# A change to a kernel

A Trainium2 kernel in raw Bass. Each change is traced through the code before it is run; then its result is given, and at the end why.

## The inputs

From the reference program:

~~~python
kernel_name = 'mk_gnn_preln_d1_gnn_r8_8e445e'
_drawn_inputs = setup_inputs
def setup_inputs(seed: int=0):
    np.random.seed(seed)
    _w = jnp.asarray
    def _rec_inputs():
        import jax
        import jax.numpy as jnp
        _gk = jax.random.key(seed)
        x = -0.000202 + 1 * jax.random.normal(jax.random.fold_in(_gk, 1), (12500, 64), jnp.float32)
        src = jax.random.randint(jax.random.fold_in(_gk, 2), (400000,), 0, 12500, jnp.int32)
        dst = jnp.minimum((12500 * jax.random.uniform(jax.random.fold_in(_gk, 3), (400000,)) ** 2.0).astype(jnp.int32), 99999)
        _o = jnp.argsort(dst, stable=True)
        src = src[_o]
        dst = dst[_o]
        edge_weight1 = -0.000414295 + 0.999828 * jax.random.normal(jax.random.fold_in(_gk, 12), (400000, 1), jnp.float32)
        return (x, src, dst, edge_weight1)
    x, src, dst, edge_weight1 = _rec_inputs()
    def _L0_gnn_setup():
        import jax, jax.numpy as jnp
        import numpy as np
        N_NODES = 12500
        N_EDGES = 200000
        IN_FEATS = 64
        OUT_FEATS = 64
        EDGE_FEATS = 1
        key = jax.random.key(seed)
        ks = jax.random.split(key, 6)
        h = jax.random.normal(ks[0], (N_NODES, IN_FEATS), dtype=jnp.float32)
        e = jax.random.normal(ks[1], (N_EDGES, EDGE_FEATS), dtype=jnp.float32)
        src = jax.random.randint(ks[2], (N_EDGES,), 0, N_NODES, dtype=jnp.int32)
        dst = jax.random.randint(ks[3], (N_EDGES,), 0, N_NODES, dtype=jnp.int32)
        cat_dim = 2 * IN_FEATS + EDGE_FEATS
        W1 = jax.random.normal(ks[4], (cat_dim, OUT_FEATS), dtype=jnp.float32) / np.sqrt(cat_dim)
        b1 = jnp.zeros((OUT_FEATS,), dtype=jnp.float32)
        W2 = jax.random.normal(ks[5], (OUT_FEATS, OUT_FEATS), dtype=jnp.float32) / np.sqrt(OUT_FEATS)
        b2 = jnp.zeros((OUT_FEATS,), dtype=jnp.float32)
        return {'h': h, 'e': e, 'src': src, 'dst': dst, 'W1': W1, 'b1': b1, 'W2': W2, 'b2': b2}
    _L0_gnn_all = _L0_gnn_setup()
    _L0_gnn_in = {k: v for k, v in _L0_gnn_all.items() if k in ('W1', 'b1', 'W2', 'b2')}
    del _L0_gnn_all
    return {'x': x, 'src': src, 'dst': dst, 'edge_weight1': edge_weight1, 'L0_gnn_W1': _L0_gnn_in['W1'], 'L0_gnn_b1': _L0_gnn_in['b1'], 'L0_gnn_W2': _L0_gnn_in['W2'], 'L0_gnn_b2': _L0_gnn_in['b2']}
def setup_inputs(seed=0):
    import zlib
    import numpy as np
    out = dict(_drawn_inputs(seed))
    spreads = {'L0_gnn_b1': (0.0, 0.1), 'L0_gnn_b2': (0.0, 0.1)}
    factors = {'edge_weight1': 4.986}
    for name, (base, spread) in spreads.items():
        noise = np.random.default_rng([zlib.crc32(name.encode()), seed]).standard_normal(out[name].shape)
        drawn = base * np.exp(spread * noise) if base else spread * noise
        out[name] = jnp.asarray(drawn.astype(out[name].dtype))
    for name, factor in factors.items():
        out[name] = (out[name] * factor).astype(out[name].dtype)
    return out
~~~

## The kernel

This version passes the check below. Parts that the changes do not touch are left out, as marked.

~~~python
import concourse.bass as bass
from concourse import mybir
from contextlib import ExitStack
def preln_gnn_layer(nc, x, src_cols, dst_cols, edge_cols, dst_flat, w1, b1, w2, b2, consts, out,
                    NODES, EDGES):
    fp32, bf16, i32 = mybir.dt.float32, mybir.dt.bfloat16, mybir.dt.int32
    ALU, ACT, AX = mybir.AluOpType, mybir.ActivationFunctionType, mybir.AxisListType
    ds = bass.ds
    P = 128
    F = 64
    TILES = EDGES // P
    WINDOWS = -(-NODES // P)
    TAIL = NODES - (WINDOWS - 1) * P
    EXTRA = WINDOWS - 1
    VISITS = TILES + EXTRA
    G = 6
    SLOTS = 3
    BATCHES = VISITS // G
    TURNS = BATCHES // SLOTS
    assert TILES * P == EDGES and BATCHES * G == VISITS and TURNS * SLOTS == BATCHES
    TILE_TURNS = TILES // (SLOTS * G)
    assert TILE_TURNS * SLOTS * G + G <= TILES and EXTRA < TILE_TURNS - 1
    COLS = VISITS + G
    GROUP = 8
    GROUPS = -(-WINDOWS // GROUP)
    EPS = 1e-5
    FAR = float(1 << 20)
    CHECK_P = 125
    CHECK_N = EDGES // CHECK_P
    assert CHECK_P * CHECK_N == EDGES and WINDOWS % 2 == 0
    SORT_SLOTS = 5
    SORT_TURNS = TILES // SORT_SLOTS
    assert SORT_SLOTS * SORT_TURNS == TILES
    def group_windows(g):
        return min(GROUP, WINDOWS - g * GROUP)
    a_table = nc.dram_tensor("a_table", (WINDOWS * P, F), fp32).ap()
    sorted_src = nc.dram_tensor("sorted_src", (EDGES, 1), i32).ap()
    sorted_dst = nc.dram_tensor("sorted_dst", (EDGES, 1), i32).ap()
    sorted_edge = nc.dram_tensor("sorted_edge", (EDGES, 1), fp32).ap()
    a_rows = a_table.rearrange("(w p) f -> p w f", p=P)
    with ExitStack() as ctx:
        def sb(name, shape, dt):
            return ctx.enter_context(nc.sbuf_tensor(name, shape, dt))
        def pb(name, shape, dt):
            return ctx.enter_context(nc.psum_tensor(name, shape, dt))
        def sem(name):
            return ctx.enter_context(nc.semaphore(name))
        cst = sb("cst", [P, 3 * P + 1], fp32)
        ident = cst[:, 0:P]
        iota = cst[:, P:2 * P]
        before = cst[:, 2 * P:3 * P]
        next_first = cst[:, 3 * P:3 * P + 1]
        ones = sb("ones", [P, P], fp32)
        ident_bf = sb("ident_bf", [P, P], bf16)
        eps_col = sb("eps_col", [P, 1], fp32)
        w1a = sb("w1a", [P, P], fp32)
        w1b = sb("w1b", [P, P], fp32)
        w2d = sb("w2d", [P, P], fp32)
        we_rows = sb("we_rows", [P, F], fp32)
        b1_rows = sb("b1_rows", [P, F], fp32)
        b2_rows = sb("b2_rows", [P, F], fp32)
        node_buf = sb("node_buf", [P, WINDOWS * (F + 1)], fp32)
        x_sb = node_buf[:, 0:WINDOWS * F].rearrange("p (w f) -> p w f", f=F)
        ends = sb("ends", [P, 2 * COLS], i32)
        dst_sb = ends[:, 0:COLS]
        src_sb = ends[:, COLS:2 * COLS]
        x_again = ends[:, 0:WINDOWS * F].bitcast(fp32).rearrange("p (w f) -> p w f", f=F)
        EARLY = COLS // (GROUP * F) * GROUP
        edge_sb = sb("edge_sb", [P, COLS], fp32)
        base_sb = sb("base_sb", [P, COLS], i32)
        rel_sb = base_sb[:, :].bitcast(fp32)
        win_row = sb("win_row", [1, G + COLS], i32)
        acc = [sb("acc", [P, WINDOWS, F + 1], fp32)[:, :, :], node_buf[:, :].rearrange("p (w f) -> p w f", f=F + 1)]
        b_table = sb("b_table", [P, WINDOWS, 3, F], bf16)
        stat = sb("stat", [P, 5, WINDOWS], fp32)
        viol = sb("viol", [P, 1], fp32)
# ... lines 77 to 83 left out
        loop_buf = sb("loop_buf", [P, 3, SLOTS * G * F], fp32)
        ew, pre, rest = (loop_buf[:, n, :].rearrange("p (s g f) -> p s g f", s=SLOTS, g=G) for n in range(3))
        a_stage = a_edge[:, :, :, :].rearrange("p s g f -> p (s g f)")[:, 0:2 * GROUP * F].rearrange("p (s n) -> p s n", s=2)
        square = loop_buf[:, 0, 0:2 * GROUP * F].rearrange("p (s n) -> p s n", s=2)
        b_rest = loop_buf[:, 1:3, :].rearrange("p a n -> p (a n)")[:, 0:3 * GROUP * F].rearrange("p (s n) -> p s n", s=3)
# ... lines 89 to 93 left out
        check_a = acc[0].rearrange("p w f -> p (w f)")[0:CHECK_P, 0:CHECK_N + 1].bitcast(i32)
        check_b = b_table[:, :, :, :].rearrange("p w s f -> p (w s f)").bitcast(fp32)[0:CHECK_P, 0:CHECK_N]
        h_t = x_sb[:, :, :].rearrange("p w f -> p (w f)").rearrange("p (k n) -> p k n", n=P)
        sums = b_table[:, :, :, :].rearrange("p w s f -> p (w s f)").bitcast(fp32)[:, 0:WINDOWS * F]
        less = b_table[:, :, :, :].rearrange("p w s f -> p (w s f)").bitcast(fp32)
        bank = [pb(f"bank{i}", [P, 512], fp32) for i in range(7)]
# ... lines 100 to 102 left out
        s_cst = sem("s_cst")
        s_setup = sem("s_setup")
        s_x = [sem(f"s_x{i}") for i in range(2)]
        s_x_again = sem("s_x_again")
        s_flat = sem("s_flat")
        s_src = sem("s_src")
        s_dst = sem("s_dst")
        s_edge = sem("s_edge")
        s_base = sem("s_base")
        s_viol = sem("s_viol")
        s_violsum = sem("s_violsum")
        s_flag = sem("s_flag")
        s_ln = sem("s_ln")
        s_sq = sem("s_sq")
        s_std = sem("s_std")
        s_h = sem("s_h")
        s_ht_ps = sem("s_ht_ps")
        s_ht = sem("s_ht")
        s_a_ps = sem("s_a_ps")
        s_a_sb = sem("s_a_sb")
        s_a_out = [sem(f"s_a_out{i}") for i in range(2)]
        s_b_ps = sem("s_b_ps")
        s_bfull = sem("s_bfull")
        s_bhi = sem("s_bhi")
        s_brest = sem("s_brest")
        s_bmid = sem("s_bmid")
        s_blo = sem("s_blo")
        s_prep = sem("s_prep")
# ... lines 131 to 133 left out
        s_tables = sem("s_tables")
# ... lines 135 to 149 left out
        s_acc = sem("s_acc")
# ... lines 151 to 197 left out
        def vector_sort(dve):
# ... lines 199 to 210 left out
            STEPS = 7
# ... lines 212 to 251 left out
        def load_windows(eng, regs, first):
            eng.reg_load(regs, win_row[0:1, ds(first, G)])
            return [eng.snap(r, min_val=0, max_val=WINDOWS - 1) for r in regs]
        def a_table_done(eng):
            for i in range(2):
                eng.wait_ge(s_a_out[i], 16 * len(range(i, GROUPS, 2)))
        block = ctx.enter_context(nc.Block())
        @block.sync
        def _(sp):
            sp.dma_start(cst[:, :], consts).then_inc(s_cst, 16)
            full = x[0:(WINDOWS - 1) * P, :].rearrange("(w p) f -> p w f", p=P)
            for g in range(GROUPS):
                n = group_windows(g)
                if g >= 2:
                    sp.wait_ge(s_x[g % 2], 16 * (g // 2))
                if g == GROUPS - 1:
                    sp.wait_ge(s_setup, 1)
                    if n > 1:
                        sp.dma_start(x_sb[:, g * GROUP:WINDOWS - 1, :], full[:, g * GROUP:WINDOWS - 1, :]).then_inc(s_x[g % 2], 16)
                    sp.dma_start(x_sb[0:TAIL, WINDOWS - 1, :], x[(WINDOWS - 1) * P:NODES, :]).then_inc(s_x[g % 2], 16)
                else:
                    sp.dma_start(x_sb[:, g * GROUP:g * GROUP + n, :], full[:, g * GROUP:g * GROUP + n, :]).then_inc(s_x[g % 2], 16)
            for g in range(GROUPS):
                n = group_windows(g)
                sp.wait_ge(s_a_sb, g + 1)
                sp.dma_start(a_rows[:, g * GROUP:g * GROUP + n, :],
                             a_stage[:, g % 2, 0:n * F].rearrange("p (w f) -> p w f", f=F)).then_inc(s_a_out[g % 2], 16)
            sp.wait_ge(s_tables, 1)
            def load_indices(turn, slot):
                sp.dma_start(idx[:, slot, :], src_sb[:, ds((turn * SLOTS + slot) * G, G)]).then_inc(s_idx[slot], 16)
            def load_turn(turn):
                for slot in range(SLOTS):
                    sp.wait_ge(s_gather[slot], turn * (16 * G))
                    load_indices(turn, slot)
            for slot in range(SLOTS):
# ... lines 287 to 306 left out
            for g in range(GROUPS):
# ... lines 308 to 314 left out
                if last:
                    sp.dma_start(out[(WINDOWS - 1) * P:NODES, :], x_again[0:TAIL, WINDOWS - 1, :]).then_inc(s_out, 16)
            sp.wait_ge(s_out, 16 * (GROUPS + 1))
        @block.scalar
        def _(act):
            act.wait_ge(s_setup, 1)
            for k in range(2):
                act.dma_start(w1a[k * F:(k + 1) * F, k * F:(k + 1) * F], w1[0:F, :]).then_inc(s_cst, 16)
                act.dma_start(w1b[k * F:(k + 1) * F, k * F:(k + 1) * F], w1[F:2 * F, :]).then_inc(s_cst, 16)
                act.dma_start(w2d[k * F:(k + 1) * F, k * F:(k + 1) * F], w2).then_inc(s_cst, 16)
            act.dma_start(we_rows[:, :], w1[2 * F:2 * F + 1, :].partition_broadcast(P) if False else w1[2 * F:2 * F + 1, :].to_broadcast([P, F])).then_inc(s_cst, 16)
            act.dma_start(b1_rows[:, :], b1.unsqueeze(0).to_broadcast([P, F])).then_inc(s_cst, 16)
            act.dma_start(b2_rows[:, :], b2.unsqueeze(0).to_broadcast([P, F])).then_inc(s_cst, 16)
            rows = dst_flat.rearrange("(p n) -> p n", p=CHECK_P)
            act.dma_start(check_a[:, 0:CHECK_N], rows).then_inc(s_flat, 16)
            with nc.allow_non_contiguous_dma("one value a row"):
                act.dma_start(check_a[0:CHECK_P - 1, CHECK_N:CHECK_N + 1], rows[1:CHECK_P, 0:1]).then_inc(s_flat, 16)
            act.dma_start(base_sb[:, 0:TILES], dst_cols[0:1, :].to_broadcast([P, TILES])).then_inc(s_base, 16)
            act.dma_start(dst_sb[:, 0:TILES], dst_cols).then_inc(s_dst, 16)
            act.dma_start(src_sb[:, 0:TILES], src_cols).then_inc(s_src, 16)
            act.dma_start(edge_sb[:, 0:TILES], edge_cols).then_inc(s_edge, 16)
            for g in range(GROUPS):
                n = group_windows(g)
                w = slice(g * GROUP, g * GROUP + n)
                act.wait_ge(s_ln, 3 * g + 2 if False else 5 * g + 3)
                if g >= 2:
                    act.wait_ge(s_ln, 5 * (g - 2) + 4)
                nc.scalar.activation(square[:, g % 2, 0:n * F], x_sb[:, w, :].rearrange("p w f -> p (w f)"), ACT.Square).then_inc(s_sq, 1)
                act.wait_ge(s_ln, 5 * g + 4)
                nc.scalar.activation(stat[:, 3, w], stat[:, 2, w], ACT.Sqrt, bias=eps_col[:, :], scale=1.0 / F).then_inc(s_std, 1)
            for g in range(GROUPS):
                n = group_windows(g)
                act.wait_ge(s_ht_ps, g + 1)
                nc.scalar.copy(h_t[:, g * 4:g * 4 + n // 2, :].rearrange("p k n -> p (k n)"), bank[g % 2][:, 0:n * F]).then_inc(s_ht, 1)
                act.wait_ge(s_a_ps, g + 1)
                if g >= 2:
                    act.wait_ge(s_a_out[g % 2], 16 * (g // 2))
                nc.scalar.copy(a_stage[:, g % 2, 0:n * F], bank[2 + g % 2][:, 0:n * F]).then_inc(s_a_sb, 1)
            for g in range(GROUPS):
                n = group_windows(g)
                w = slice(g * GROUP, g * GROUP + n)
                act.wait_ge(s_bfull, g + 1)
                nc.scalar.copy(b_table[:, w, 0, :], b_rest[:, 0, 0:n * F].rearrange("p (w f) -> p w f", f=F)).then_inc(s_bhi, 1)
                act.wait_ge(s_brest, g + 1)
                nc.scalar.copy(b_table[:, w, 1, :], b_rest[:, 1, 0:n * F].rearrange("p (w f) -> p w f", f=F)).then_inc(s_bmid, 1)
            def one_hot_out(batch, slot):
                act.wait_ge(s_t, batch + 1)
                nc.scalar.copy(onehot_t[:, slot, :, :], bank_t[slot]).then_inc(s_oht, 1)
            act.wait_ge(s_tables, 1)
            one_hot_out(0, 0)
            with act.Fori(0, TURNS) as turn:
                for slot in range(SLOTS):
                    batch = turn * SLOTS + slot
                    act.wait_ge(s_pre, batch + 1)
                    nc.scalar.activation(r_hi[:, slot, :, 0:F], pre[:, slot, :, :], ACT.Relu).then_inc(s_hi, 1)
                    act.wait_ge(s_rest, batch + 1)
                    nc.scalar.copy(r_mid[:, slot, :, :], rest[:, slot, :, :]).then_inc(s_mid, 1)
                    one_hot_out(batch + 1, (slot + 1) % SLOTS)
            for g in range(GROUPS):
                n = group_windows(g)
                act.wait_ge(s_ft_ps, g + 1)
                nc.scalar.copy(sums[:, g * GROUP * F:(g * GROUP + n) * F], bank[g % 2][:, 0:n * F]).then_inc(s_ft, 1)
        @block.gpsimd
        def _(pool):
            pool.wait_ge(s_flag, 1)
            unsorted = pool.value_load(flag[0:1, 0:1], min_val=0, max_val=1)
            with pool.If(unsorted):
                pool_sort(pool)
            a_table_done(pool)
            used = pool.alloc_register("used")
            pool.reg_mov(used, 1)
            def gather(turn, slot, first):
                pool.wait_ge(s_idx[slot], (turn + 1) * 16)
                if not first:
                    pool.wait_ge(s_u, used)
                    pool.reg_alu(used, used, 1, ALU.add)
                for v in range(G):
                    pool.indirect_dma_start(a_edge[:, slot, v, :], None, a_table,
                                            bass.IndirectOffsetOnAxis(idx[:, slot, v:v + 1], 0)).then_inc(s_gather[slot], 16)
            for slot in range(SLOTS):
                gather(0, slot, True)
            with pool.Fori(1, TURNS) as turn:
                for slot in range(SLOTS):
                    gather(turn, slot, False)
            pool.wait_ge(s_acc, G * (BATCHES + 1) + 2)
            for g in range(GROUPS):
                n = group_windows(g)
                w = slice(g * GROUP, g * GROUP + n)
                nc.gpsimd.tensor_tensor(sums[:, g * GROUP * F:(g * GROUP + n) * F].rearrange("p (w f) -> p w f", f=F), acc[0][:, w, 0:F], acc[1][:, w, 0:F], ALU.add).then_inc(s_sums, 1)
        @block.vector
        def _(dve):
            nc.vector.memset(w1a[:, :], 0.0)
            nc.vector.memset(w1b[:, :], 0.0)
            nc.vector.memset(w2d[:, :], 0.0)
            nc.vector.memset(x_sb[F:P, WINDOWS - 1, :], 0.0)
            nc.vector.memset(check_a[96:CHECK_P, CHECK_N:CHECK_N + 1], NODES)
            nc.vector.memset(eps_col[:, :], EPS)
            nc.vector.memset(ones[:, :], 1.0).then_inc(s_setup, 1)
            dve.wait_ge(s_cst, 16 * 10)
            nc.vector.tensor_copy(ident_bf[:, :], ident).then_inc(s_setup, 1)
            for g in range(GROUPS):
                n = group_windows(g)
                w = slice(g * GROUP, g * GROUP + n)
                many = [P, n, F]
                dve.wait_ge(s_x[g % 2], 16 * (g // 2 + 1) if g < GROUPS - 1 else 16 * (g // 2 + 1 + (n > 1)))
                nc.vector.tensor_reduce(stat[:, 0, w], x_sb[:, w, :], AX.X, ALU.add).then_inc(s_ln, 1)
                dve.wait_ge(s_ln, 5 * g + 1)
                nc.vector.tensor_scalar(stat[:, 1, w], stat[:, 0, w], 1.0 / F, None, ALU.mult).then_inc(s_ln, 1)
                dve.wait_ge(s_ln, 5 * g + 2)
                nc.vector.tensor_tensor(x_sb[:, w, :], x_sb[:, w, :], stat[:, 1, w].unsqueeze(2).to_broadcast(many), ALU.subtract).then_inc(s_ln, 1)
                dve.wait_ge(s_sq, g + 1)
                nc.vector.tensor_reduce(stat[:, 2, w], square[:, g % 2, 0:n * F].rearrange("p (w f) -> p w f", f=F), AX.X, ALU.add).then_inc(s_ln, 1)
                dve.wait_ge(s_std, g + 1)
                nc.vector.reciprocal(stat[:, 4, w], stat[:, 3, w]).then_inc(s_ln, 1)
                dve.wait_ge(s_ln, 5 * g + 5)
                nc.vector.scalar_tensor_tensor(x_sb[:, w, :], x_sb[:, w, :], 0.0, stat[:, 4, w].unsqueeze(2).to_broadcast(many),
                                               ALU.max, ALU.mult).then_inc(s_h, 1)
            dve.wait_ge(s_flat, 32)
            nc.vector.tensor_tensor(check_b, check_a[:, 0:CHECK_N], check_a[:, 1:CHECK_N + 1], ALU.is_gt).then_inc(s_viol, 1)
            nc.vector.memset(viol[:, :], 0.0).then_inc(s_viol, 1)
            dve.wait_ge(s_viol, 2)
            nc.vector.tensor_reduce(viol[0:CHECK_P, :], check_b, AX.X, ALU.max).then_inc(s_viol, 1)
            dve.wait_ge(s_violsum, 1)
            nc.vector.tensor_scalar(flag[0:1, 0:1], bank[4][0:1, 0:1], 1.0, None, ALU.min).then_inc(s_flag, 1)
            dve.wait_ge(s_base, 16)
            dve.wait_ge(s_dst, 16)
            dve.wait_ge(s_src, 16)
            dve.wait_ge(s_edge, 16)
            dve.wait_ge(s_flag, 1)
            unsorted = dve.value_load(flag[0:1, 0:1], min_val=0, max_val=1)
            with dve.If(unsorted):
                vector_sort(dve)
            nc.vector.memset(win_row[:, :], 0).then_inc(s_prep, 1)
            dve.wait_ge(s_prep, 1)
            nc.vector.tensor_scalar(win_row[0:1, G:G + TILES], base_sb[0:1, 0:TILES], 7, None, ALU.arith_shift_right).then_inc(s_prep, 1)
            nc.vector.tensor_copy(win_row[0:1, G + TILES:G + VISITS], iota[0:1, 1:WINDOWS]).then_inc(s_prep, 1)
            nc.vector.tensor_scalar(check_b[0:EXTRA, 0:TILES], base_sb[0:EXTRA, 0:TILES], next_first[0:EXTRA, :], 0.0,
                                    ALU.is_lt, ALU.add, accum_out=counts[0:EXTRA, :]).then_inc(s_prep, 1)
            dve.wait_ge(s_prep, 4)
            nc.vector.tensor_scalar(diag[0:EXTRA, :], ident[0:EXTRA, 0:EXTRA], counts[0:EXTRA, :], None, ALU.mult).then_inc(s_count, 1)
            nc.vector.tensor_scalar(base_sb[:, 0:TILES], base_sb[:, 0:TILES], -P, None, ALU.bitwise_and).then_inc(s_prep, 1)
            dve.wait_ge(s_prep, 5)
            nc.vector.tensor_tensor(rel_sb[:, 0:TILES], dst_sb[:, 0:TILES], base_sb[:, 0:TILES], ALU.subtract).then_inc(s_prep, 1)
            nc.vector.memset(rel_sb[:, VISITS:COLS], -1.0)
            nc.vector.memset(edge_sb[:, VISITS:COLS], 0.0)
            dve.wait_ge(s_count_ps, 1)
            tiles_before = bank[5][:, 0:EXTRA]
            nc.vector.tensor_scalar(extra_tile[0:1, :], bank[5][0:1, 0:EXTRA], -1.0, 0.0, ALU.add, ALU.max).then_inc(s_extra, 1)
            nc.vector.tensor_scalar(extra_base[:, :], tiles_before, 0.0, FAR, ALU.is_equal, ALU.mult).then_inc(s_prep, 1)
            dve.wait_ge(s_prep, 7)
            nc.vector.scalar_tensor_tensor(extra_base[:, :], iota[:, 1:WINDOWS], float(P), extra_base[:, :], ALU.mult, ALU.add).then_inc(s_prep, 1)
            for g in range(GROUPS):
                n = group_windows(g)
                w = slice(g * GROUP, g * GROUP + n)
                c = slice(0, n * F)
                dve.wait_ge(s_b_ps, g + 1)
                if g >= 1:
                    dve.wait_ge(s_bmid, g)
                nc.vector.tensor_tensor(b_rest[:, 0, c].rearrange("p (w f) -> p w f", f=F),
                                        bank[g % 2][:, c].rearrange("p (w f) -> p w f", f=F),
                                        b1_rows[:, :].unsqueeze(1).to_broadcast([P, n, F]), ALU.add).then_inc(s_bfull, 1)
                dve.wait_ge(s_bhi, g + 1)
                nc.vector.tensor_tensor(b_rest[:, 1, c].rearrange("p (w f) -> p w f", f=F),
                                        b_rest[:, 0, c].rearrange("p (w f) -> p w f", f=F), b_table[:, w, 0, :], ALU.subtract).then_inc(s_brest, 1)
                dve.wait_ge(s_bmid, g + 1)
                nc.vector.tensor_tensor(b_table[:, w, 2, :], b_rest[:, 1, c].rearrange("p (w f) -> p w f", f=F),
                                        b_table[:, w, 1, :], ALU.subtract).then_inc(s_blo, 1)
            nc.vector.memset(acc[0], 0.0).then_inc(s_acc, 1)
            nc.vector.memset(acc[1], 0.0).then_inc(s_acc, 1)
            nc.vector.memset(bank_seg, 0.0).then_inc(s_seg, 1)
            nc.vector.memset(r_hi[:, :, :, F:F + 1], 1.0).then_inc(s_tables, 1)
            window_regs = [dve.alloc_register(f"dve_window{v}") for v in range(G)]
            def one_hots(batch, slot):
                nc.vector.tensor_tensor(onehot[:, slot, :, :], rel_sb[:, ds(batch * G, G)].unsqueeze(2).to_broadcast([P, G, P]),
                                        iota.unsqueeze(1).to_broadcast([P, G, P]), ALU.is_equal).then_inc(s_oh, 1)
            def edge_terms(batch, slot):
                nc.vector.tensor_tensor(ew[:, slot, :, :], edge_sb[:, ds(batch * G, G)].unsqueeze(2).to_broadcast([P, G, F]),
                                        we_rows[:, :].unsqueeze(1).to_broadcast([P, G, F]), ALU.mult).then_inc(s_ew, 1)
# ... lines 493 to 530 left out
            for g in range(GROUPS):
# ... lines 532 to 543 left out
                dve.wait_ge(s_fx, 2 * g + 2)
                nc.vector.tensor_tensor(x_again[:, w, :], x_again[:, w, :], edge_bias, ALU.add).then_inc(s_fx, 1)
                dve.wait_ge(s_fx, 2 * g + 3)
                dve.wait_ge(s_f_ps, g + 1)
                nc.vector.tensor_tensor(x_again[:, w, :], x_again[:, w, :], bank[2 + g % 2][:, 0:n * F].rearrange("p (w f) -> p w f", f=F), ALU.add).then_inc(s_fin, 1)
        @block.tensor
        def _(pe):
            pe.wait_ge(s_setup, 2)
            for g in range(GROUPS):
                n = group_windows(g)
                pe.wait_ge(s_h, g + 1)
                if g >= 2:
                    pe.wait_ge(s_ht, g - 1)
                for k in range(n // 2):
                    w = g * GROUP + 2 * k
                    last = nc.tensor.transpose(bank[g % 2][:, k * P:(k + 1) * P], x_sb[:, w:w + 2, :].rearrange("p w f -> p (w f)"), ident)
                last.then_inc(s_ht_ps, 1)
                pe.wait_ge(s_ht, g + 1)
                if g >= 2:
                    pe.wait_ge(s_a_sb, g - 1)
                for k in range(n // 2):
                    last = nc.tensor.matmul(bank[2 + g % 2][:, k * P:(k + 1) * P], h_t[:, g * 4 + k, :], w1a[:, :], start=True, stop=True)
                last.then_inc(s_a_ps, 1)
            pe.wait_ge(s_viol, 3)
            nc.tensor.matmul(bank[4][:, 0:1], ones[:, :], viol[:, :], start=True, stop=True).then_inc(s_violsum, 1)
# ... lines 569 to 572 left out
            pe.wait_ge(s_count, 1)
            nc.tensor.matmul(bank[5][:, 0:EXTRA], ones[0:EXTRA, :], diag[0:EXTRA, :], start=True, stop=True).then_inc(s_count_ps, 1)
            for g in range(GROUPS):
                n = group_windows(g)
# ... lines 577 to 582 left out
            def transposes(batch, slot):
                pe.wait_ge(s_oh, batch + 1)
                for v in range(G):
                    last = nc.tensor.transpose(bank_t[slot][:, v, :], onehot[:, slot, v, :], ident_bf[:, :])
                last.then_inc(s_t, 1)
# ... lines 588 to 628 left out
def kernel(x, src, dst, edge_weight1, L0_gnn_W1, L0_gnn_b1, L0_gnn_W2, L0_gnn_b2):
# ... lines 630 to 633 left out
    P = 128
# ... lines 635 to 637 left out
    consts = np.concatenate([
        np.eye(P, dtype=np.float32),
        np.tile(np.arange(P, dtype=np.float32), (P, 1)),
# ... lines 641 to 650 left out
    args = [nc.dram_tensor(n, a.shape, mb.dt.from_np(a.dtype), kind="ExternalInput").ap() for n, a in arrays.items()]
    out = nc.dram_tensor("out", (nodes, feats), mb.dt.float32, kind="ExternalOutput").ap()
# ... lines 653 to 656 left out
~~~

## The check

Each version is built for the chip and then run in the instruction-level simulator with its race detector on. The run must end, and the outputs must be finite and agree with the reference within bounds. A version can fail by a data race, a semaphore race, a deadlock, NaN or inf, wrong values, a read of memory that it has not written, or a refusal by the build. The simulator fills memory that was never written with NaN and refuses most reads of bytes that still belong to an earlier tile. The race detector takes semaphore waits and drains, with what follows from them, as order. Queue order serves between TensorE's matmuls and transposes, except in the row-tile case below; on another engine it does not order a compute instruction's write after an earlier compute instruction's read, whatever the distance. It also counts as data races, when nothing orders them, two engines on one PSUM bank and 32-partition quadrant, reads included; two matmuls from different row tiles of one tiling mode into one bank and quadrant; and two Pool instructions in which different Q7 cores both read or both write the same 16 partitions, the cores being counted from each operand's start partition. A wait on an engine's compute instruction covers its earlier compute instructions. Most reads of SBUF or PSUM bytes last written under another tensor's name are refused, padding included.

## Change 1, to the kernel above

~~~diff
--- before.py
+++ after.py
@@ -28,6 +28,9 @@
     CHECK_P = 125
     CHECK_N = EDGES // CHECK_P
     assert CHECK_P * CHECK_N == EDGES and WINDOWS % 2 == 0
+    CHECK_PIECES = 5
+    PIECE = CHECK_N // CHECK_PIECES
+    assert PIECE * CHECK_PIECES == CHECK_N
     SORT_SLOTS = 5
     SORT_TURNS = TILES // SORT_SLOTS
     assert SORT_SLOTS * SORT_TURNS == TILES
@@ -73,7 +76,8 @@
         acc = [sb("acc", [P, WINDOWS, F + 1], fp32)[:, :, :], node_buf[:, :].rearrange("p (w f) -> p w f", f=F + 1)]
         b_table = sb("b_table", [P, WINDOWS, 3, F], bf16)
         stat = sb("stat", [P, 5, WINDOWS], fp32)
-        viol = sb("viol", [P, 1], fp32)
+        viol = sb("viol", [P, CHECK_PIECES + 2], fp32)
+        zero_col = sb("zero_col", [P, 1], fp32)
         flag = sb("flag", [1, 1], i32)
         counts = sb("counts", [P, 1], fp32)
         diag = sb("diag", [P, EXTRA], fp32)
@@ -85,7 +89,7 @@
         ew, pre, rest = (loop_buf[:, n, :].rearrange("p (s g f) -> p s g f", s=SLOTS, g=G) for n in range(3))
         a_stage = a_edge[:, :, :, :].rearrange("p s g f -> p (s g f)")[:, 0:2 * GROUP * F].rearrange("p (s n) -> p s n", s=2)
         square = loop_buf[:, 0, 0:2 * GROUP * F].rearrange("p (s n) -> p s n", s=2)
-        b_rest = loop_buf[:, 1:3, :].rearrange("p a n -> p (a n)")[:, 0:3 * GROUP * F].rearrange("p (s n) -> p s n", s=3)
+        b_rest = loop_buf[:, 1:3, :].rearrange("p a n -> p (a n)")[:, 0:4 * GROUP * F].rearrange("p (s n) -> p s n", s=4)
         onehot = sb("onehot", [P, SLOTS, G, P], bf16)
         onehot_t = sb("onehot_t", [P, SLOTS, G, P], bf16)
         r_hi = sb("r_hi", [P, SLOTS, G, F + 1], bf16)
@@ -101,19 +105,26 @@
         bank_b = [bank[3 + s][:, 0:G * F].rearrange("p (g f) -> p g f", g=G) for s in range(3)]
         bank_seg = bank[6][:, 0:G * (F + 1)].rearrange("p (g f) -> p g f", g=G)
         s_cst = sem("s_cst")
+        s_w = sem("s_w")
         s_setup = sem("s_setup")
-        s_x = [sem(f"s_x{i}") for i in range(2)]
+        s_x = [sem(f"s_x{i}") for i in range(GROUPS)]
         s_x_again = sem("s_x_again")
         s_flat = sem("s_flat")
         s_src = sem("s_src")
         s_dst = sem("s_dst")
         s_edge = sem("s_edge")
         s_base = sem("s_base")
+        s_diff = sem("s_diff")
         s_viol = sem("s_viol")
+        s_ordered = sem("s_ordered")
         s_violsum = sem("s_violsum")
         s_flag = sem("s_flag")
-        s_ln = sem("s_ln")
+        s_sum = sem("s_sum")
+        s_mean = sem("s_mean")
+        s_xc = sem("s_xc")
         s_sq = sem("s_sq")
+        s_var = sem("s_var")
+        s_inv = sem("s_inv")
         s_std = sem("s_std")
         s_h = sem("s_h")
         s_ht_ps = sem("s_ht_ps")
@@ -262,21 +273,26 @@
             full = x[0:(WINDOWS - 1) * P, :].rearrange("(w p) f -> p w f", p=P)
             for g in range(GROUPS):
                 n = group_windows(g)
-                if g >= 2:
-                    sp.wait_ge(s_x[g % 2], 16 * (g // 2))
                 if g == GROUPS - 1:
                     sp.wait_ge(s_setup, 1)
-                    if n > 1:
-                        sp.dma_start(x_sb[:, g * GROUP:WINDOWS - 1, :], full[:, g * GROUP:WINDOWS - 1, :]).then_inc(s_x[g % 2], 16)
-                    sp.dma_start(x_sb[0:TAIL, WINDOWS - 1, :], x[(WINDOWS - 1) * P:NODES, :]).then_inc(s_x[g % 2], 16)
+                    sp.dma_start(x_sb[:, g * GROUP:WINDOWS - 1, :], full[:, g * GROUP:WINDOWS - 1, :]).then_inc(s_x[g], 16)
+                    sp.dma_start(x_sb[0:TAIL, WINDOWS - 1, :], x[(WINDOWS - 1) * P:NODES, :]).then_inc(s_x[g], 16)
                 else:
-                    sp.dma_start(x_sb[:, g * GROUP:g * GROUP + n, :], full[:, g * GROUP:g * GROUP + n, :]).then_inc(s_x[g % 2], 16)
+                    sp.dma_start(x_sb[:, g * GROUP:g * GROUP + n, :], full[:, g * GROUP:g * GROUP + n, :]).then_inc(s_x[g], 16)
+            rows = dst_flat.rearrange("(p n) -> p n", p=CHECK_P)
+            sp.dma_start(check_a[:, 0:CHECK_N], rows).then_inc(s_flat, 16)
+            with nc.allow_non_contiguous_dma("one value a row"):
+                sp.dma_start(check_a[0:CHECK_P - 1, CHECK_N:CHECK_N + 1], rows[1:CHECK_P, 0:1]).then_inc(s_flat, 16)
+            sp.dma_start(base_sb[:, 0:TILES], dst_cols[0:1, :].to_broadcast([P, TILES])).then_inc(s_base, 16)
+            sp.dma_start(src_sb[:, 0:TILES], src_cols).then_inc(s_src, 16)
+            sp.dma_start(dst_sb[:, 0:TILES], dst_cols).then_inc(s_dst, 16)
+            sp.dma_start(edge_sb[:, 0:TILES], edge_cols).then_inc(s_edge, 16)
             for g in range(GROUPS):
                 n = group_windows(g)
                 sp.wait_ge(s_a_sb, g + 1)
                 sp.dma_start(a_rows[:, g * GROUP:g * GROUP + n, :],
                              a_stage[:, g % 2, 0:n * F].rearrange("p (w f) -> p w f", f=F)).then_inc(s_a_out[g % 2], 16)
-            sp.wait_ge(s_tables, 1)
+            sp.wait_ge(s_ordered, 1)
             def load_indices(turn, slot):
                 sp.dma_start(idx[:, slot, :], src_sb[:, ds((turn * SLOTS + slot) * G, G)]).then_inc(s_idx[slot], 16)
             def load_turn(turn):
@@ -319,44 +335,48 @@
         def _(act):
             act.wait_ge(s_setup, 1)
             for k in range(2):
-                act.dma_start(w1a[k * F:(k + 1) * F, k * F:(k + 1) * F], w1[0:F, :]).then_inc(s_cst, 16)
-                act.dma_start(w1b[k * F:(k + 1) * F, k * F:(k + 1) * F], w1[F:2 * F, :]).then_inc(s_cst, 16)
-                act.dma_start(w2d[k * F:(k + 1) * F, k * F:(k + 1) * F], w2).then_inc(s_cst, 16)
-            act.dma_start(we_rows[:, :], w1[2 * F:2 * F + 1, :].partition_broadcast(P) if False else w1[2 * F:2 * F + 1, :].to_broadcast([P, F])).then_inc(s_cst, 16)
-            act.dma_start(b1_rows[:, :], b1.unsqueeze(0).to_broadcast([P, F])).then_inc(s_cst, 16)
-            act.dma_start(b2_rows[:, :], b2.unsqueeze(0).to_broadcast([P, F])).then_inc(s_cst, 16)
-            rows = dst_flat.rearrange("(p n) -> p n", p=CHECK_P)
-            act.dma_start(check_a[:, 0:CHECK_N], rows).then_inc(s_flat, 16)
-            with nc.allow_non_contiguous_dma("one value a row"):
-                act.dma_start(check_a[0:CHECK_P - 1, CHECK_N:CHECK_N + 1], rows[1:CHECK_P, 0:1]).then_inc(s_flat, 16)
-            act.dma_start(base_sb[:, 0:TILES], dst_cols[0:1, :].to_broadcast([P, TILES])).then_inc(s_base, 16)
-            act.dma_start(dst_sb[:, 0:TILES], dst_cols).then_inc(s_dst, 16)
-            act.dma_start(src_sb[:, 0:TILES], src_cols).then_inc(s_src, 16)
-            act.dma_start(edge_sb[:, 0:TILES], edge_cols).then_inc(s_edge, 16)
-            for g in range(GROUPS):
-                n = group_windows(g)
-                w = slice(g * GROUP, g * GROUP + n)
-                act.wait_ge(s_ln, 3 * g + 2 if False else 5 * g + 3)
-                if g >= 2:
-                    act.wait_ge(s_ln, 5 * (g - 2) + 4)
-                nc.scalar.activation(square[:, g % 2, 0:n * F], x_sb[:, w, :].rearrange("p w f -> p (w f)"), ACT.Square).then_inc(s_sq, 1)
-                act.wait_ge(s_ln, 5 * g + 4)
-                nc.scalar.activation(stat[:, 3, w], stat[:, 2, w], ACT.Sqrt, bias=eps_col[:, :], scale=1.0 / F).then_inc(s_std, 1)
-            for g in range(GROUPS):
-                n = group_windows(g)
-                act.wait_ge(s_ht_ps, g + 1)
-                nc.scalar.copy(h_t[:, g * 4:g * 4 + n // 2, :].rearrange("p k n -> p (k n)"), bank[g % 2][:, 0:n * F]).then_inc(s_ht, 1)
-                act.wait_ge(s_a_ps, g + 1)
-                if g >= 2:
-                    act.wait_ge(s_a_out[g % 2], 16 * (g // 2))
-                nc.scalar.copy(a_stage[:, g % 2, 0:n * F], bank[2 + g % 2][:, 0:n * F]).then_inc(s_a_sb, 1)
-            for g in range(GROUPS):
-                n = group_windows(g)
-                w = slice(g * GROUP, g * GROUP + n)
-                act.wait_ge(s_bfull, g + 1)
-                nc.scalar.copy(b_table[:, w, 0, :], b_rest[:, 0, 0:n * F].rearrange("p (w f) -> p w f", f=F)).then_inc(s_bhi, 1)
-                act.wait_ge(s_brest, g + 1)
-                nc.scalar.copy(b_table[:, w, 1, :], b_rest[:, 1, 0:n * F].rearrange("p (w f) -> p w f", f=F)).then_inc(s_bmid, 1)
+                act.dma_start(w1a[k * F:(k + 1) * F, k * F:(k + 1) * F], w1[0:F, :]).then_inc(s_w, 16)
+                act.dma_start(w1b[k * F:(k + 1) * F, k * F:(k + 1) * F], w1[F:2 * F, :]).then_inc(s_w, 16)
+                act.dma_start(w2d[k * F:(k + 1) * F, k * F:(k + 1) * F], w2).then_inc(s_w, 16)
+            act.dma_start(we_rows[:, :], w1[2 * F:2 * F + 1, :].to_broadcast([P, F])).then_inc(s_w, 16)
+            act.dma_start(b1_rows[:, :], b1.unsqueeze(0).to_broadcast([P, F])).then_inc(s_w, 16)
+            act.dma_start(b2_rows[:, :], b2.unsqueeze(0).to_broadcast([P, F])).then_inc(s_w, 16)
+            for step in range(GROUPS + 4):
+                if step < GROUPS:
+                    g, n = step, group_windows(step)
+                    act.wait_ge(s_xc, g + 1)
+                    if g >= 2:
+                        act.wait_ge(s_var, g - 1)
+                    nc.scalar.activation(square[:, g % 2, 0:n * F], x_sb[:, g * GROUP:g * GROUP + n, :].rearrange("p w f -> p (w f)"),
+                                         ACT.Square).then_inc(s_sq, 1)
+                if 1 <= step <= GROUPS:
+                    g, n = step - 1, group_windows(step - 1)
+                    w = slice(g * GROUP, g * GROUP + n)
+                    act.wait_ge(s_var, g + 1)
+                    nc.scalar.activation(stat[:, 3, w], stat[:, 2, w], ACT.Sqrt, bias=eps_col[:, :], scale=1.0 / F).then_inc(s_std, 1)
+                if 3 <= step < GROUPS + 3:
+                    g, n = step - 3, group_windows(step - 3)
+                    act.wait_ge(s_ht_ps, g + 1)
+                    nc.scalar.copy(h_t[:, g * 4:g * 4 + n // 2, :].rearrange("p k n -> p (k n)"), bank[g % 2][:, 0:n * F]).then_inc(s_ht, 1)
+                if 4 <= step:
+                    g, n = step - 4, group_windows(step - 4)
+                    act.wait_ge(s_a_ps, g + 1)
+                    if g >= 2:
+                        act.wait_ge(s_a_out[g % 2], 16 * (g // 2))
+                    nc.scalar.copy(a_stage[:, g % 2, 0:n * F], bank[2 + g % 2][:, 0:n * F]).then_inc(s_a_sb, 1)
+            for step in range(GROUPS + 1):
+                if step < GROUPS:
+                    g, n = step, group_windows(step)
+                    act.wait_ge(s_bfull, g + 1)
+                    nc.scalar.copy(b_table[:, g * GROUP:g * GROUP + n, 0, :], b_rest[:, g % 2, 0:n * F].rearrange("p (w f) -> p w f", f=F)).then_inc(s_bhi, 1)
+                    cells = slice(g * GROUP * F, (g + 1) * GROUP * F if g < GROUPS - 1 else WINDOWS * (F + 1))
+                    size = cells.stop - cells.start
+                    last = nc.scalar.copy(node_buf[:, cells], zero_col[:, :].to_broadcast([P, size]))
+                if step >= 1:
+                    g, n = step - 1, group_windows(step - 1)
+                    act.wait_ge(s_brest, g + 1)
+                    nc.scalar.copy(b_table[:, g * GROUP:g * GROUP + n, 1, :], b_rest[:, 2 + g % 2, 0:n * F].rearrange("p (w f) -> p w f", f=F)).then_inc(s_bmid, 1)
+            last.then_inc(s_acc, 1)
             def one_hot_out(batch, slot):
                 act.wait_ge(s_t, batch + 1)
                 nc.scalar.copy(onehot_t[:, slot, :, :], bank_t[slot]).then_inc(s_oht, 1)
@@ -376,6 +396,29 @@
                 nc.scalar.copy(sums[:, g * GROUP * F:(g * GROUP + n) * F], bank[g % 2][:, 0:n * F]).then_inc(s_ft, 1)
         @block.gpsimd
         def _(pool):
+            nc.gpsimd.memset(w1a[:, :], 0.0)
+            nc.gpsimd.memset(w1b[:, :], 0.0)
+            nc.gpsimd.memset(w2d[:, :], 0.0)
+            nc.gpsimd.memset(x_sb[F:P, WINDOWS - 1, :], 0.0)
+            nc.gpsimd.memset(check_a[96:CHECK_P, CHECK_N:CHECK_N + 1], NODES)
+            nc.gpsimd.memset(eps_col[:, :], EPS)
+            nc.gpsimd.memset(zero_col[:, :], 0.0)
+            nc.gpsimd.memset(viol[:, :], 0.0)
+            nc.gpsimd.memset(ones[:, :], 1.0).then_inc(s_setup, 1)
+            pool.wait_ge(s_cst, 16)
+            nc.gpsimd.tensor_copy(ident_bf[:, :], ident).then_inc(s_setup, 1)
+            for g in range(GROUPS):
+                n = group_windows(g)
+                w = slice(g * GROUP, g * GROUP + n)
+                pool.wait_ge(s_mean, g + 1)
+                nc.gpsimd.tensor_tensor(x_sb[:, w, :], x_sb[:, w, :], stat[:, 1, w].unsqueeze(2).to_broadcast([P, n, F]), ALU.subtract).then_inc(s_xc, 1)
+                k = g - (GROUPS - CHECK_PIECES)
+                if k >= 0:
+                    c = slice(k * PIECE, (k + 1) * PIECE)
+                    pool.wait_ge(s_flat, 32)
+                    nc.gpsimd.tensor_tensor(check_b[:, c], check_a[:, k * PIECE + 1:(k + 1) * PIECE + 1], check_a[:, c], ALU.subtract).then_inc(s_diff, 1)
+            pool.wait_ge(s_diff, CHECK_PIECES)
+            nc.gpsimd.memset(acc[0], 0.0).then_inc(s_acc, 1)
             pool.wait_ge(s_flag, 1)
             unsorted = pool.value_load(flag[0:1, 0:1], min_val=0, max_val=1)
             with pool.If(unsorted):
@@ -403,37 +446,32 @@
                 nc.gpsimd.tensor_tensor(sums[:, g * GROUP * F:(g * GROUP + n) * F].rearrange("p (w f) -> p w f", f=F), acc[0][:, w, 0:F], acc[1][:, w, 0:F], ALU.add).then_inc(s_sums, 1)
         @block.vector
         def _(dve):
-            nc.vector.memset(w1a[:, :], 0.0)
-            nc.vector.memset(w1b[:, :], 0.0)
-            nc.vector.memset(w2d[:, :], 0.0)
-            nc.vector.memset(x_sb[F:P, WINDOWS - 1, :], 0.0)
-            nc.vector.memset(check_a[96:CHECK_P, CHECK_N:CHECK_N + 1], NODES)
-            nc.vector.memset(eps_col[:, :], EPS)
-            nc.vector.memset(ones[:, :], 1.0).then_inc(s_setup, 1)
-            dve.wait_ge(s_cst, 16 * 10)
-            nc.vector.tensor_copy(ident_bf[:, :], ident).then_inc(s_setup, 1)
-            for g in range(GROUPS):
-                n = group_windows(g)
-                w = slice(g * GROUP, g * GROUP + n)
-                many = [P, n, F]
-                dve.wait_ge(s_x[g % 2], 16 * (g // 2 + 1) if g < GROUPS - 1 else 16 * (g // 2 + 1 + (n > 1)))
-                nc.vector.tensor_reduce(stat[:, 0, w], x_sb[:, w, :], AX.X, ALU.add).then_inc(s_ln, 1)
-                dve.wait_ge(s_ln, 5 * g + 1)
-                nc.vector.tensor_scalar(stat[:, 1, w], stat[:, 0, w], 1.0 / F, None, ALU.mult).then_inc(s_ln, 1)
-                dve.wait_ge(s_ln, 5 * g + 2)
-                nc.vector.tensor_tensor(x_sb[:, w, :], x_sb[:, w, :], stat[:, 1, w].unsqueeze(2).to_broadcast(many), ALU.subtract).then_inc(s_ln, 1)
-                dve.wait_ge(s_sq, g + 1)
-                nc.vector.tensor_reduce(stat[:, 2, w], square[:, g % 2, 0:n * F].rearrange("p (w f) -> p w f", f=F), AX.X, ALU.add).then_inc(s_ln, 1)
-                dve.wait_ge(s_std, g + 1)
-                nc.vector.reciprocal(stat[:, 4, w], stat[:, 3, w]).then_inc(s_ln, 1)
-                dve.wait_ge(s_ln, 5 * g + 5)
-                nc.vector.scalar_tensor_tensor(x_sb[:, w, :], x_sb[:, w, :], 0.0, stat[:, 4, w].unsqueeze(2).to_broadcast(many),
-                                               ALU.max, ALU.mult).then_inc(s_h, 1)
-            dve.wait_ge(s_flat, 32)
-            nc.vector.tensor_tensor(check_b, check_a[:, 0:CHECK_N], check_a[:, 1:CHECK_N + 1], ALU.is_gt).then_inc(s_viol, 1)
-            nc.vector.memset(viol[:, :], 0.0).then_inc(s_viol, 1)
-            dve.wait_ge(s_viol, 2)
-            nc.vector.tensor_reduce(viol[0:CHECK_P, :], check_b, AX.X, ALU.max).then_inc(s_viol, 1)
+            for step in range(GROUPS + 2):
+                if step < GROUPS:
+                    g, n = step, group_windows(step)
+                    w = slice(g * GROUP, g * GROUP + n)
+                    dve.wait_ge(s_x[g], 16 if g < GROUPS - 1 else 32)
+                    nc.vector.tensor_reduce(stat[:, 0, w], x_sb[:, w, :], AX.X, ALU.add).then_inc(s_sum, 1)
+                    dve.wait_ge(s_sum, g + 1)
+                    nc.vector.tensor_scalar(stat[:, 1, w], stat[:, 0, w], 1.0 / F, None, ALU.mult).then_inc(s_mean, 1)
+                if 1 <= step <= GROUPS:
+                    g, n = step - 1, group_windows(step - 1)
+                    w = slice(g * GROUP, g * GROUP + n)
+                    dve.wait_ge(s_sq, g + 1)
+                    nc.vector.tensor_reduce(stat[:, 2, w], square[:, g % 2, 0:n * F].rearrange("p (w f) -> p w f", f=F), AX.X, ALU.add).then_inc(s_var, 1)
+                if step >= 2:
+                    g, n = step - 2, group_windows(step - 2)
+                    w = slice(g * GROUP, g * GROUP + n)
+                    dve.wait_ge(s_std, g + 1)
+                    nc.vector.reciprocal(stat[:, 4, w], stat[:, 3, w]).then_inc(s_inv, 1)
+                    dve.wait_ge(s_inv, g + 1)
+                    nc.vector.scalar_tensor_tensor(x_sb[:, w, :], x_sb[:, w, :], 0.0, stat[:, 4, w].unsqueeze(2).to_broadcast([P, n, F]),
+                                                   ALU.max, ALU.mult).then_inc(s_h, 1)
+            dve.wait_ge(s_diff, CHECK_PIECES)
+            dve.wait_ge(s_setup, 2)
+            nc.vector.tensor_reduce(viol[0:CHECK_P, 1:2], check_b, AX.X, ALU.min).then_inc(s_viol, 1)
+            dve.wait_ge(s_viol, 1)
+            nc.vector.tensor_scalar(viol[0:CHECK_P, 0:1], viol[0:CHECK_P, 1:2], 0.0, None, ALU.is_lt).then_inc(s_viol, 1)
             dve.wait_ge(s_violsum, 1)
             nc.vector.tensor_scalar(flag[0:1, 0:1], bank[4][0:1, 0:1], 1.0, None, ALU.min).then_inc(s_flag, 1)
             dve.wait_ge(s_base, 16)
@@ -444,16 +482,16 @@
             unsorted = dve.value_load(flag[0:1, 0:1], min_val=0, max_val=1)
             with dve.If(unsorted):
                 vector_sort(dve)
-            nc.vector.memset(win_row[:, :], 0).then_inc(s_prep, 1)
-            dve.wait_ge(s_prep, 1)
-            nc.vector.tensor_scalar(win_row[0:1, G:G + TILES], base_sb[0:1, 0:TILES], 7, None, ALU.arith_shift_right).then_inc(s_prep, 1)
+            nc.vector.memset(win_row[:, 0:G], 0)
+            nc.vector.memset(win_row[:, G + VISITS:G + COLS], 0).then_inc(s_prep, 1)
+            nc.vector.tensor_scalar(win_row[0:1, G:G + TILES], base_sb[0:1, 0:TILES], 7, None, ALU.arith_shift_right).then_inc(s_ordered, 1)
             nc.vector.tensor_copy(win_row[0:1, G + TILES:G + VISITS], iota[0:1, 1:WINDOWS]).then_inc(s_prep, 1)
             nc.vector.tensor_scalar(check_b[0:EXTRA, 0:TILES], base_sb[0:EXTRA, 0:TILES], next_first[0:EXTRA, :], 0.0,
                                     ALU.is_lt, ALU.add, accum_out=counts[0:EXTRA, :]).then_inc(s_prep, 1)
-            dve.wait_ge(s_prep, 4)
+            dve.wait_ge(s_prep, 3)
             nc.vector.tensor_scalar(diag[0:EXTRA, :], ident[0:EXTRA, 0:EXTRA], counts[0:EXTRA, :], None, ALU.mult).then_inc(s_count, 1)
             nc.vector.tensor_scalar(base_sb[:, 0:TILES], base_sb[:, 0:TILES], -P, None, ALU.bitwise_and).then_inc(s_prep, 1)
-            dve.wait_ge(s_prep, 5)
+            dve.wait_ge(s_prep, 4)
             nc.vector.tensor_tensor(rel_sb[:, 0:TILES], dst_sb[:, 0:TILES], base_sb[:, 0:TILES], ALU.subtract).then_inc(s_prep, 1)
             nc.vector.memset(rel_sb[:, VISITS:COLS], -1.0)
             nc.vector.memset(edge_sb[:, VISITS:COLS], 0.0)
@@ -461,26 +499,28 @@
             tiles_before = bank[5][:, 0:EXTRA]
             nc.vector.tensor_scalar(extra_tile[0:1, :], bank[5][0:1, 0:EXTRA], -1.0, 0.0, ALU.add, ALU.max).then_inc(s_extra, 1)
             nc.vector.tensor_scalar(extra_base[:, :], tiles_before, 0.0, FAR, ALU.is_equal, ALU.mult).then_inc(s_prep, 1)
-            dve.wait_ge(s_prep, 7)
+            dve.wait_ge(s_prep, 6)
             nc.vector.scalar_tensor_tensor(extra_base[:, :], iota[:, 1:WINDOWS], float(P), extra_base[:, :], ALU.mult, ALU.add).then_inc(s_prep, 1)
-            for g in range(GROUPS):
-                n = group_windows(g)
-                w = slice(g * GROUP, g * GROUP + n)
-                c = slice(0, n * F)
-                dve.wait_ge(s_b_ps, g + 1)
-                if g >= 1:
-                    dve.wait_ge(s_bmid, g)
-                nc.vector.tensor_tensor(b_rest[:, 0, c].rearrange("p (w f) -> p w f", f=F),
-                                        bank[g % 2][:, c].rearrange("p (w f) -> p w f", f=F),
-                                        b1_rows[:, :].unsqueeze(1).to_broadcast([P, n, F]), ALU.add).then_inc(s_bfull, 1)
-                dve.wait_ge(s_bhi, g + 1)
-                nc.vector.tensor_tensor(b_rest[:, 1, c].rearrange("p (w f) -> p w f", f=F),
-                                        b_rest[:, 0, c].rearrange("p (w f) -> p w f", f=F), b_table[:, w, 0, :], ALU.subtract).then_inc(s_brest, 1)
-                dve.wait_ge(s_bmid, g + 1)
-                nc.vector.tensor_tensor(b_table[:, w, 2, :], b_rest[:, 1, c].rearrange("p (w f) -> p w f", f=F),
-                                        b_table[:, w, 1, :], ALU.subtract).then_inc(s_blo, 1)
-            nc.vector.memset(acc[0], 0.0).then_inc(s_acc, 1)
-            nc.vector.memset(acc[1], 0.0).then_inc(s_acc, 1)
+            for step in range(GROUPS + 2):
+                if step < GROUPS:
+                    g, n = step, group_windows(step)
+                    c = slice(0, n * F)
+                    dve.wait_ge(s_b_ps, g + 1)
+                    nc.vector.tensor_tensor(b_rest[:, g % 2, c].rearrange("p (w f) -> p w f", f=F),
+                                            bank[g % 2][:, c].rearrange("p (w f) -> p w f", f=F),
+                                            b1_rows[:, :].unsqueeze(1).to_broadcast([P, n, F]), ALU.add).then_inc(s_bfull, 1)
+                if 1 <= step <= GROUPS:
+                    g, n = step - 1, group_windows(step - 1)
+                    c, w = slice(0, n * F), slice(g * GROUP, g * GROUP + n)
+                    dve.wait_ge(s_bhi, g + 1)
+                    nc.vector.tensor_tensor(b_rest[:, 2 + g % 2, c].rearrange("p (w f) -> p w f", f=F),
+                                            b_rest[:, g % 2, c].rearrange("p (w f) -> p w f", f=F), b_table[:, w, 0, :], ALU.subtract).then_inc(s_brest, 1)
+                if step >= 2:
+                    g, n = step - 2, group_windows(step - 2)
+                    c, w = slice(0, n * F), slice(g * GROUP, g * GROUP + n)
+                    dve.wait_ge(s_bmid, g + 1)
+                    nc.vector.tensor_tensor(b_table[:, w, 2, :], b_rest[:, 2 + g % 2, c].rearrange("p (w f) -> p w f", f=F),
+                                            b_table[:, w, 1, :], ALU.subtract).then_inc(s_blo, 1)
             nc.vector.memset(bank_seg, 0.0).then_inc(s_seg, 1)
             nc.vector.memset(r_hi[:, :, :, F:F + 1], 1.0).then_inc(s_tables, 1)
             window_regs = [dve.alloc_register(f"dve_window{v}") for v in range(G)]
@@ -549,23 +589,27 @@
         @block.tensor
         def _(pe):
             pe.wait_ge(s_setup, 2)
-            for g in range(GROUPS):
-                n = group_windows(g)
-                pe.wait_ge(s_h, g + 1)
-                if g >= 2:
-                    pe.wait_ge(s_ht, g - 1)
-                for k in range(n // 2):
-                    w = g * GROUP + 2 * k
-                    last = nc.tensor.transpose(bank[g % 2][:, k * P:(k + 1) * P], x_sb[:, w:w + 2, :].rearrange("p w f -> p (w f)"), ident)
-                last.then_inc(s_ht_ps, 1)
-                pe.wait_ge(s_ht, g + 1)
-                if g >= 2:
-                    pe.wait_ge(s_a_sb, g - 1)
-                for k in range(n // 2):
-                    last = nc.tensor.matmul(bank[2 + g % 2][:, k * P:(k + 1) * P], h_t[:, g * 4 + k, :], w1a[:, :], start=True, stop=True)
-                last.then_inc(s_a_ps, 1)
-            pe.wait_ge(s_viol, 3)
-            nc.tensor.matmul(bank[4][:, 0:1], ones[:, :], viol[:, :], start=True, stop=True).then_inc(s_violsum, 1)
+            pe.wait_ge(s_w, 16 * 9)
+            for step in range(GROUPS + 1):
+                if step < GROUPS:
+                    g, n = step, group_windows(step)
+                    pe.wait_ge(s_h, g + 1)
+                    if g >= 2:
+                        pe.wait_ge(s_ht, g - 1)
+                    for k in range(n // 2):
+                        w = g * GROUP + 2 * k
+                        last = nc.tensor.transpose(bank[g % 2][:, k * P:(k + 1) * P], x_sb[:, w:w + 2, :].rearrange("p w f -> p (w f)"), ident)
+                    last.then_inc(s_ht_ps, 1)
+                if step >= 1:
+                    g, n = step - 1, group_windows(step - 1)
+                    pe.wait_ge(s_ht, g + 1)
+                    if g >= 2:
+                        pe.wait_ge(s_a_sb, g - 1)
+                    for k in range(n // 2):
+                        last = nc.tensor.matmul(bank[2 + g % 2][:, k * P:(k + 1) * P], h_t[:, g * 4 + k, :], w1a[:, :], start=True, stop=True)
+                    last.then_inc(s_a_ps, 1)
+            pe.wait_ge(s_viol, 2)
+            nc.tensor.matmul(bank[4][:, 0:1], ones[:, :], viol[:, 0:1], start=True, stop=True).then_inc(s_violsum, 1)
             pe.wait_ge(s_flag, 1)
             unsorted = pe.value_load(flag[0:1, 0:1], min_val=0, max_val=1)
             with pe.If(unsorted):
~~~

### Trace

1. Hunks in the diff's order.
   - CHECK_PIECES=5, PIECE=640. `viol` grows to 7 columns and `zero_col` is new. `b_rest` gets four slots.
   - Semaphores: `s_w`, `s_x` ×13, `s_diff`, `s_ordered`; `s_ln` is split into `s_sum`, `s_mean`, `s_xc`, `s_var`, `s_inv`.
   - Sync takes the check, base, src, dst and edge loads, and its `s_tables` wait becomes `s_ordered`.
   - Scalar: pipelined LN, ht/a and b loops; it zeroes `node_buf`.
   - Pool: setup memsets, centring of x, differences of dst, memset of `acc[0]`.
   - Vector: pipelined LN, min check, `s_prep` renumbered, pipelined b split.
   - Tensor: `s_w` wait, pipelined transposes and matmuls, `viol[:, 0:1]`.

2. Sizes: WINDOWS=98, GROUPS=13 (the last has n=2), TILES=3125, VISITS=3222, COLS=3228, CHECK_N=3200=5·640. `loop_buf[:, 1:3]` holds 2·1152=2304 columns and `b_rest` needs 4·512=2048, so it fits. `viol` and `zero_col` add a few dozen bytes per partition; no sum is needed.

3. Setup: is every byte written before its reader? Pool's `ones` memset carries `s_setup` 1 and covers the eight earlier memsets. Scalar waits for it before the weight DMAs, and Sync before the tail x DMA and the check DMAs. Pool adds `ident_bf` after `s_cst` 16. `s_w` gets 6+3=9 increments of 16, which matches `16 * 9`. Vector uses `b1_rows` after `s_b_ps`, behind the Tensor wait on `s_w`. This closes.

4. Do different Q7 cores clash? The memset of `x_sb[F:P, 97]` starts at partition 64, so core 0 writes partitions 64-79; the g=12 centring starts at 0, where core 4 has them. Between them stand `s_mean` 13, behind `s_x[12]` 32, behind Sync's `s_setup` wait. The `check_a[96:125]` memset and the later difference read are joined by `s_flat` 32 in the same way. The `acc[0]` memset waits for `s_diff` 5. The GPSIMD caution that consecutive Pool instructions do not synchronise the cores is met by these waits.

5. LN pipeline. g=0: reduce gives `s_sum` 1, mean `s_mean` 1, Pool `s_xc` 1, Square `s_sq` 1, `s_var` 1, Sqrt `s_std` 1, reciprocal, `s_h` 1. Middle, g=6: `square[0]` is rewritten after `s_var` 5, which is the variance of group 4. Last, g=12: `s_x[12]` is awaited at 32 for its two DMAs. The stat slices are disjoint. Can the engines lock? At Scalar step 6, ht(3) needs h(3) from Vector step 5, which needs only Square(4) and Sqrt(3), both earlier on Scalar. a(2) needs matmul(2), behind ht(2). No cycle.

6. Order check. Differences are next minus current; minimum below 0 becomes 1 in `viol[0:125, 0:1]`. Partitions 125-127 keep Pool's zeros. Row 124 ends against NODES, giving a nonnegative difference. `s_viol` goes to 2 and Tensor waits for 2. The sum in `bank[4]` is right.

7. `s_prep`: both edge memsets 1, iota copy 2, counts 3, wait 3. The shift carries `s_ordered`, yet it precedes the iota copy, so the wait covers its read of `base_sb` before the in-place mask. Mask 4, wait 4, subtract 5, `extra_base` 6, wait 6, final 7. `win_row` is covered: 0-5, 6-3130, 3131-3227, 3228-3233. Whether a left-out line awaits `s_prep` 8 is not visible.

8. Zeroing `node_buf`: group g's 512 columns are the h_t columns of group g. Scalar waits for `s_bfull` g+1, behind `s_b_ps` g+1, hence after Tensor's read. The last slice, 6144-6370, covers the padding. Closed.

9. `s_acc` is now raised by Pool and by Scalar. While only these two have raised it, a wait for 2 needs both; a wait for 1 could be met by either. The waits are in `accumulate`, which is left out, so this stays open.

10. The b split, Vector order by step: step 0 bfull(0); step 1 bfull(1), rest(0); step 2 bfull(2), rest(1), lo(0); step 3 bfull(3), rest(2), lo(1). lo(0) reads `b_rest[:, 2 + g % 2, c]`, slot 2. rest(2) writes slot 2. Both are Vector instructions, read then write. Is the write held until the read is complete?

11. Waits between lo(0) and rest(2) are `dve.wait_ge(s_b_ps, 4)` and `dve.wait_ge(s_bhi, 3)`. `s_bhi` 3 comes from Scalar hi(2), which waited for `s_bfull` 3, that is bfull(2). bfull(2) is issued before lo(0), so it covers nothing of lo(0). Scalar's mid(1), awaited only later, depends on rest(1), also before lo(0). lo(0) raises `s_blo` 1, and no printed line between waits for it.

12. Could Tensor's left-out wait inside the b matmuls close it through `s_b_ps` 4? A wait there on `s_bfull`, `s_brest` or `s_bmid` for group g-2 reaches at most rest(1), before lo(0). A wait on `s_blo` for group g-2 would stop bfull(2), since lo(0) is issued after bfull(2): a hang instead. So no bank-reuse wait of that kind closes the pair. In the old order hi(g+1) waited on a bfull issued after lo(g), which did close it; the new order takes that away.

13. The same question for slots 0 and 1: rest(0) reads slot 0 at step 1, bfull(2) writes it at step 2. The removed line `dve.wait_ge(s_bmid, g)` used to cover rest. Now only `s_bhi` 1 (before rest(0)) and `s_b_ps` 3 stand there; `s_bmid` 1 is awaited after bfull(2). On the printed lines this is a second unordered read and write. Both repeat through the last groups.

14. Is Vector's queue enough? The Trainium skill's VectorE page says the DRAIN is a start-to-start gap and not a data-visibility fence; for write after read, the check states that queue order off TensorE does not count, whatever the distance.

15. Weighing: the slot reuse in `b_rest` is unordered on every run and comes before the main loop, whatever `accumulate` awaits on `s_acc`. A hang or semaphore race would need left-out lines. The forecast is a data race on `b_rest`, between Vector's own reads (`rest`, `lo`) and its later writes.

Verdict before the run: it fails with a data race (chance of passing: 10 in 100).

### Result

The version was refused by the build.

~~~text
AssertionError: tensor_tensor on nc.gpsimd: subtract with in0 dt.int32, in1 dt.int32 and out dt.float32 has no Pool-engine datapath: with a floating-point out the Pool engine runs only pow, or add, subtract and mult on floating-point inputs (neuron-cc: NCC_IBIR766 "the Pool engine only supports pow/add/subtract/mult for float TensorTensor", or NCC_IXCG966 / NCC_IXCG083 when in0 is a 32- or 64-bit integer); use nc.vector.tensor_tensor
  line 697, in kernel: preln_gnn_layer(nc, *args, out, nodes, edges)
  line 397, in preln_gnn_layer: @block.gpsimd
  line 419, in _: nc.gpsimd.tensor_tensor(check_b[:, c], check_a[:, k * PIECE + 1:(k + 1) * PIECE + 1], check_a[:, c], ALU.subtract).then_inc(s_diff, 1)
~~~

## Why change 1 failed

Another version passed the same check. Against the failing version (the hunks that bear on the fault; 3 others are left out):

~~~diff
--- before.py
+++ after.py
@@ -97,6 +97,7 @@
         r_lo = sb("r_lo", [P, SLOTS, G, F], bf16)
         check_a = acc[0].rearrange("p w f -> p (w f)")[0:CHECK_P, 0:CHECK_N + 1].bitcast(i32)
         check_b = b_table[:, :, :, :].rearrange("p w s f -> p (w s f)").bitcast(fp32)[0:CHECK_P, 0:CHECK_N]
+        check_d = check_b.bitcast(i32)
         h_t = x_sb[:, :, :].rearrange("p w f -> p (w f)").rearrange("p (k n) -> p k n", n=P)
         sums = b_table[:, :, :, :].rearrange("p w s f -> p (w s f)").bitcast(fp32)[:, 0:WINDOWS * F]
         less = b_table[:, :, :, :].rearrange("p w s f -> p (w s f)").bitcast(fp32)
@@ -416,7 +420,7 @@
                 if k >= 0:
                     c = slice(k * PIECE, (k + 1) * PIECE)
                     pool.wait_ge(s_flat, 32)
-                    nc.gpsimd.tensor_tensor(check_b[:, c], check_a[:, k * PIECE + 1:(k + 1) * PIECE + 1], check_a[:, c], ALU.subtract).then_inc(s_diff, 1)
+                    nc.gpsimd.tensor_tensor(check_d[:, c], check_a[:, k * PIECE + 1:(k + 1) * PIECE + 1], check_a[:, c], ALU.subtract).then_inc(s_diff, 1)
             pool.wait_ge(s_diff, CHECK_PIECES)
             nc.gpsimd.memset(acc[0], 0.0).then_inc(s_acc, 1)
             pool.wait_ge(s_flag, 1)
@@ -469,7 +473,7 @@
                                                    ALU.max, ALU.mult).then_inc(s_h, 1)
             dve.wait_ge(s_diff, CHECK_PIECES)
             dve.wait_ge(s_setup, 2)
-            nc.vector.tensor_reduce(viol[0:CHECK_P, 1:2], check_b, AX.X, ALU.min).then_inc(s_viol, 1)
+            nc.vector.tensor_reduce(viol[0:CHECK_P, 1:2], check_d, AX.X, ALU.min).then_inc(s_viol, 1)
             dve.wait_ge(s_viol, 1)
             nc.vector.tensor_scalar(viol[0:CHECK_P, 0:1], viol[0:CHECK_P, 1:2], 0.0, None, ALU.is_lt).then_inc(s_viol, 1)
             dve.wait_ge(s_violsum, 1)
@@ -506,6 +510,8 @@
                     g, n = step, group_windows(step)
                     c = slice(0, n * F)
                     dve.wait_ge(s_b_ps, g + 1)
+                    if g >= 2:
+                        dve.wait_ge(s_brest, g - 1)
                     nc.vector.tensor_tensor(b_rest[:, g % 2, c].rearrange("p (w f) -> p w f", f=F),
                                             bank[g % 2][:, c].rearrange("p (w f) -> p w f", f=F),
                                             b1_rows[:, :].unsqueeze(1).to_broadcast([P, n, F]), ALU.add).then_inc(s_bfull, 1)
@@ -513,6 +519,8 @@
                     g, n = step - 1, group_windows(step - 1)
                     c, w = slice(0, n * F), slice(g * GROUP, g * GROUP + n)
                     dve.wait_ge(s_bhi, g + 1)
+                    if g >= 2:
+                        dve.wait_ge(s_blo, g - 1)
                     nc.vector.tensor_tensor(b_rest[:, 2 + g % 2, c].rearrange("p (w f) -> p w f", f=F),
                                             b_rest[:, g % 2, c].rearrange("p (w f) -> p w f", f=F), b_table[:, w, 0, :], ALU.subtract).then_inc(s_brest, 1)
                 if step >= 2:
~~~

The message names the new Pool line `nc.gpsimd.tensor_tensor(check_b[:, c], check_a[:, k * PIECE + 1:(k + 1) * PIECE + 1], check_a[:, c], ALU.subtract)`. `check_a` ends in `.bitcast(i32)`, so both inputs are int32, while `check_b` is a `.bitcast(fp32)` view, so the output is float32. The deciding rule comes from the message: with a floating-point out, the Pool engine runs only pow, or add, subtract and mult on floating-point inputs. The builder asserts while it emits this instruction, before any order between engines is examined.

The old code compared the same int32 view into the same fp32 view, but on `nc.vector` with `ALU.is_gt`. The move to Pool exposed the mixed dtypes.

The repair adds `check_d = check_b.bitcast(i32)`, writes the subtraction there, and reduces `check_d` on the Vector engine. Input and output are then all int32, and the reader takes the same bytes as integers, so the cause is cured and not hidden; without the changed read, integer bits would be reduced as floats. The differences are at most 12500 in size, far below 2^24, so the Vector engine's fp32 arithmetic keeps their sign. The GPSIMD page describes an all-int32 path for add only; that subtract builds too is shown by the passing version.

On a chip. The build refuses this version, so no program exists and nothing reaches a chip.

The trace in hindsight. Step 6 went wrong. It wrote "Differences are next minus current" and checked only the arithmetic, the padding rows and the `s_viol` count. It took for granted that Pool may subtract int32 into fp32. The two printed definitions, `.bitcast(i32)` for `check_a` and `.bitcast(fp32)` for `check_b`, beside `nc.gpsimd.tensor_tensor`, showed the mixed dtypes.

Step 15 ranked a race first, though a refused build comes before any race. The reuse of `b_rest` in steps 10 to 13 stands on the printed lines but was not run. The passing version does not have it: `dve.wait_ge(s_brest, g - 1)` precedes the rewrite of slots 0 and 1, and `dve.wait_ge(s_blo, g - 1)` that of slots 2 and 3.

Step 4 looked only at later uses of the same buffers, so its closing claim that the caution "is met by these waits" goes too far. In the failing version the memsets of `x_sb[F:P, ...]` (start 64) and `check_a[96:CHECK_P, ...]` (start 96) are neighbours with no wait: core 2, then core 0, writes partitions 96-111. By the check's wording that is likely a race too; not run.

To carry over. When a `tensor_tensor` moves from the Vector engine to Pool, read the dtype of each operand through its bitcasts: with a floating-point output the message allows it there only pow, or add, subtract and mult on floating-point inputs. If the output view changes to int32, its reader has to change with it.
